# A change to a kernel

A Trainium2 kernel in raw Bass. Each change is traced through the code before it is run; then its result is given, and at the end why.

## The inputs

The reference program's inputs, by name, type and shape:

~~~text
L0_attn_x: float32 [4, 1024, 256]
L0_attn_w_attn: float32 [768, 256]
L0_attn_w_proj: float32 [256, 256]
L0_ffn_gate_w: float32 [8, 256]
L0_ffn_gate_b: float32 [8]
L0_ffn_expert_bias: float32 [8]
L0_ffn_w1: float32 [8, 256, 1024]
L0_ffn_b1: float32 [8, 1024]
L0_ffn_w2: float32 [8, 1024, 256]
L0_ffn_b2: float32 [8, 256]
~~~

## The kernel

This version passes the check below. Parts that the changes do not touch are left out, as marked.

~~~python
from contextlib import ExitStack
import concourse.bass as bass
from concourse import mybir
F32 = mybir.dt.float32
F16 = mybir.dt.float16
BF16 = mybir.dt.bfloat16
I32 = mybir.dt.int32
ALU = mybir.AluOpType
ACT = mybir.ActivationFunctionType
X_AX = mybir.AxisListType.X
AX_XY = mybir.AxisListType.XY
B, T, D = 4, 1024, 256
NT = B * T
NC = NT // 128
CPB = T // 128
H = 16
E = 8
F = 1024
NS = NT // 128 + E - 1
XSH = 10
R = 8
LAG = 12
NR = 8
# ... lines 24 to 31 stand in the diff
class Count:
    def __init__(self, sem):
        self.sem, self.n = sem, 0
    def up(self):
        self.n += 1
        return self.sem
def on(c):
    return 0 <= c < NC
def n_inter(c):
# ... lines 41 to 47 stand in the diff
            return ctx.enter_context(nc.sbuf_tensor(name, shape, dt))
        def sem(name):
            return ctx.enter_context(nc.semaphore(name))
        PSS = {i: ctx.enter_context(nc.psum_tensor(f"ps{i}", [128, 1024 if i == 3 else 512], F32))
               for i in (0, 1, 2, 3, 5, 6, 7)}
        PS = [PSS[i][:, 0:512] if i != 4 else PSS[3][:, 512:1024] for i in range(8)]
        W = sb("W", [128, E * 8192], F16)
        ST = sb("ST", [128, 4096], F32)
        CT = sb("CT", [128, C_N], F32)
        XR = [sb(f"XR{i}", [128, 512], F32) for i in range(R)]
        xT = [sb(f"xT{i}", [128, 512], F16) for i in range(2)]
        WA = sb("WA", [128, 2, 2, 776], F16)
        AR = sb("AR", [128, 8960], F32)
        L = sb("L", [128, NC, E], F32)
# ... lines 62 to 78 left out
        BMD = sb("BMD", [8, 9], F32)
        EM = sb("EM", [128, E, 2], F32)
        EB = sb("EB", [128, E], F32)
        EH = sb("EH", [128, E], I32)
        SC = sb("SC", [128, E, 2], I32)
        SB = sb("SB", [128, E], I32)
        TAs = sb("TAs", [128, E, 2], I32)
        ni = sb("ni", [128, 4], I32)
        SV = sb("SV", [128, 2], I32)
        def ar(a, n, dt=F32):
            v = AR[:, a:a + n]
            return v if dt == F32 else v.bitcast(dt)
        def cc(a, n, p=128):
# ... lines 92 to 98 stand in the diff
        YT1 = ar(5632, 512)
        Y32 = ar(6144, 256)
# ... lines 101 to 107 stand in the diff
        SQ = ar(1552, 776, BF16).rearrange("p (k n) -> p k n", k=2)
        ONF = ar(3200, 128)
        ON2 = ar(1888, 128)[0:2, :]
        TRI = ar(3328, 128)
        ID32 = cc(C_ID, 128)
        PSC = [PS[i] for i in (2, 3, 4, 7)]
        PMX = PS[1][0:2, 264:392]
        PMA = PS[1][:, 392:394]
        PBX = PS[7][0:8, 0:128]
# ... lines 117 to 123 stand in the diff
        RST = RT[:, 0:D_N]
        TT = RT[:, 72:144]
        TTC = TT.rearrange("p (e c) -> p e c", e=E)
        OX = RT[:, 144:180].bitcast(BF16)
        OXC = OX.rearrange("p (e c) -> p e c", e=E)
        OA = RT[:, 180:308].bitcast(BF16).rearrange("p (c e) -> p c e", e=E)
        R1, R2 = (RT[:, o:o + 64].rearrange("p (c e) -> p c e", e=E) for o in (308, 372))
        M1 = RT[:, 436:444]
        RO, KS, OB = (RT[:, 444 + 32 * i:476 + 32 * i] for i in range(3))
        PL, KT = (RT[:, 540 + 16 * i:556 + 16 * i].bitcast(F16) for i in range(2))
        NSF, CSF, NX, GBS = (RT[:, 572 + 8 * i:580 + 8 * i] for i in range(4))
        BAS = RT[:, 604:608].bitcast(BF16)
        C16 = VA[:, 0:D_N16 // 2].bitcast(F16)
# ... lines 137 to 141 left out
        PRK = PS[1][:, 400:472].rearrange("p (e c) -> p e c", e=E)
        WAF = WA[:, :, :, :].rearrange("p l k n -> p (l k n)")
        GE = WAF[:, 1248:1248 + 14 * 5 * NP].bitcast(F32).rearrange("p (s e) -> p s e", e=7)
        ESF, ESP = (WAF[:, o:o + 10 * NP].bitcast(F32) for o in (1810, 1890))
        IDZ, IDP = (WAF[:, o:o + 2 * NS].bitcast(F32) for o in (1970, 2050))
        PKF = WAF[:, 2130:2130 + 2 * NP].bitcast(F32)
        AO = [t[:, :].bitcast(F16).rearrange("p (n c) -> p n c", c=8) for t in XR[0:4]]
        wt = cc(C_WT, 8)
        NG = 6
        XG = [ar(o, 512) for o in (0, 512, 1024, 1536, 7168, 7680)]
        B2 = ar(2048, 2048)
        OUT = [ar(4096 + i * 256, 256) for i in range(3)]
        RB = [ar(4864 + i * 256, 256) for i in range(3)]
        es, ids = (ar(6656 + i * NS, NS, I32) for i in range(2))
        pk = ar(6656 + 2 * NS, NP, I32)
        XT16 = [ar(6144 + i * 256, 256, F16) for i in range(2)]
# ... lines 158 to 160 left out
        PT = PS[6][:, 0:256].bitcast(F16)
# ... lines 162 to 164 left out
        def bc(ap, n):
            return ap.rearrange("p (c o) -> p c o", o=1).broadcast_to((128, ap.shape[1], n))
        def bm(ap, n):
            return ap.rearrange("p (o c) -> p o c", o=1).broadcast_to((128, n, ap.shape[1]))
        def quarter(n):
            return (w1, w2)[n % 8 // 4][n // 8][:, n % 4 * 512:n % 4 * 512 + 512]
# ... lines 171 to 182 left out
        def eights(p, first):
            g = (p - first) // 8
            return g if (p - first) % 8 == 0 and 0 <= g < NC // 8 else None
        def new_quarters(p):
            if p < NC:
                return range(max(2 * (p - 5), 0), max(2 * (p - 4), 0))
            return range(min(2 * (NC - 5) + 3 * (p - NC), NW), min(2 * (NC - 5) + 3 * (p - NC) + 3, NW))
        def experts(engine, tile, unit, s, n):
            n = min(n, NS - s)
            _, v = nc.values_load_multi_w_load_instructions(
                tile[0:1, s:s + n], engines=(engine,), min_val=0, max_val=(E - 1) * unit,
                skip_runtime_bounds_check_because="a slot's expert is a sum of E - 1 comparisons, each 0 or 1")
            return {s + i: v[i] for i in range(n)}
# ... lines 196 to 201 stand in the diff
        d_ws = [sem(f"d_ws{i}") for i in range(4)]
        d_gat = [sem(f"d_gat{i}") for i in range(NG)]
        d_sca = [sem(f"d_sca{i}") for i in range(3)]
        p_ones, p_id, p_one16, p_tri, p_v32 = (sem(n) for n in ("p_ones", "p_id", "p_one16", "p_tri", "p_v32"))
        t_bmx, v_bmd, t_bma, v_eb1 = (sem(n) for n in ("t_bmx", "v_bmd", "t_bma", "v_eb1"))
        v_sq, a_sq, t_sq, v_sv, a_wa, v_wa, v_bm = (sem(n) for n in ("v_sq", "a_sq", "t_sq", "v_sv", "a_wa", "v_wa", "v_bm"))
        names = ("sums", "na", "nn", "nb", "xh", "xl", "xt", "xTc", "qk", "relu", "exp", "phi", "km", "sc", "pv", "ktr", "kt",
                 "vg", "vh", "lg", "in", "st", "t32", "y1", "yt1", "y", "yt2", "y2", "pr", "res")
        S = {n: sem(f"s_{n}") for n in names}
        s_ = [sem(f"s_s{i}") for i in range(4)]
        v_wmx, a_wsc, a_whi, p_wlo = (sem(n) for n in ("v_wmx", "a_wsc", "a_whi", "p_wlo"))
        v_mx, t_mx, v_mm, t_mxa, v_sc, v_ffn = (sem(n) for n in ("v_mx", "t_mx", "v_mm", "t_mxa", "v_sc", "v_ffn"))
        p_tt, p_carry, v_ro, p_pl = (sem(n) for n in ("p_tt", "p_carry", "v_ro", "p_pl"))
# ... lines 215 to 220 left out
        def sync(e):
            def load_x(c):
                if c >= R:
                    e.wait_ge(d_scr[c % R], 16 * (c // R))
                e.dma_start(XR[c % R][:, 256:512], xr[c * 128:(c + 1) * 128, :]).then_inc(d_x[c % R], 16)
            def load_max(n):
                if n >= 4:
                    e.wait_ge(v_wmx, n - 3)
                e.dma_start(staged(n, 0), quarter(n)).then_inc(d_wm[n % 4], 16)
            def load_split(n):
                if n >= 4:
                    e.wait_ge(p_wlo, n - 3)
                e.dma_start(staged(n, 1), quarter(n)).then_inc(d_ws[n % 4], 16)
            load_x(0)
            load_x(1)
            for k in range(2):
# ... lines 237 to 242 stand in the diff
            for n in range(4):
                load_max(n)
            for c in range(2, 4):
                load_x(c)
            e.dma_start(WPF, wp).then_inc(d_wp, 16)
            for c in range(4, R):
                load_x(c)
            for n in range(4):
                load_split(n)
            for p in range(NC + 5):
                c = p - 5
                if on(c):
# ... lines 255 to 259 left out
                if p == 2:
                    e.wait_ge(v_wa, 2)
                    e.dma_start(RST, cst2).then_inc(d_cst2, 16)
                if p == NC:
                    e.wait_ge(v_wmx, NW)
                    e.dma_start(C16, cst3).then_inc(d_c16, 16)
# ... lines 266 to 268 left out
                if on(c) and c + R < NC:
                    load_x(c + R)
            e.dma_start(B2, b2).then_inc(d_b2, 16)
        def tensor(e):
            e.wait_ge(p_one16, 1)
            for k in range(2):
# ... lines 275 to 278 left out
                for i in range(2):
                    a = e.matmul(PS[3 + i][:, 0:388], one16[:, :], SQ[:, k, i * 388:(i + 1) * 388],
                                 start=(k == 0), stop=(k == 1))
            a.then_inc(t_sq, 1)
            def xt(c):
# ... lines 284 to 286 left out
                if c >= 1:
                    e.wait_ge(S["phi"], c)
# ... lines 289 to 293 left out
            def qk(c):
                e.wait_ge(S["xTc"], c + 1)
                if c == 0:
                    e.wait_ge(v_wa, 1)
                if c >= 1:
                    e.wait_ge(S["kt"], c)
                for j in range(4):
                    n = 0
                    for k in range(2):
                        for xl_, wl in ((0, 0), (1, 0), (0, 1)):
                            n += 1
                            a = e.matmul(PS[0][:, j * 128:(j + 1) * 128], WA[:, wl, k, j * 128:(j + 1) * 128],
                                         x_part(c, xl_, k), start=(n == 1), stop=(n == 6))
                a.then_inc(S["qk"], 1)
            def vg(c):
                if c == 0:
                    e.wait_ge(v_wa, 2)
                if c >= 1:
                    e.wait_ge(S["lg"], c)
                    e.wait_ge(S["vh"], c)
                if (c + 1) // 4 >= 1:
                    e.wait_ge(v_sc, 3 * ((c + 1) // 4))
                if eights(c + 1, 13) in (0, 1, 2):
                    e.wait_ge(v_own, eights(c + 1, 13) + 1)
                n = 0
                for k in range(2):
                    for xl_, wl in ((0, 0), (0, 1), (1, 0)):
                        n += 1
                        a = e.matmul(PS[1][:, 0:264], x_part(c, xl_, k), WA[:, wl, k, 512:776],
                                     start=(n == 1), stop=(n == 6))
                a.then_inc(S["vg"], 1)
# ... lines 325 to 331 stand in the diff
                if c == 0:
                    e.wait_ge(v_sv, 1)
                    e.wait_ge(v_eb1, 1)
                else:
                    for r in range(4):
                        e.wait_ge(s_[r], c)
                if c >= 2:
                    e.wait_ge(S["res"], c - 1)
# ... lines 340 to 359 stand in the diff
                if c >= 1:
                    e.wait_ge(S["y1"], c)
                for i in range(2):
                    e.wait_ge(s_[2 * i], c + 1)
                    e.wait_ge(s_[2 * i + 1], c + 1)
                    for g in range(2):
                        for t in range(2):
                            for o in range(2):
                                j, b = 2 * g + i, 2 * t + o
# ... lines 369 to 375 stand in the diff
                    return
                e.wait_ge(S["kt"], c + 1)
                e.wait_ge(S["vh"], c + 1)
# ... lines 379 to 387 stand in the diff
                if c == 0:
                    e.wait_ge(v_eb1, 1)
                e.wait_ge(s_[0], min(c + 2, NC))
# ... lines 391 to 397 stand in the diff
                for k in range(2):
                    a = e.transpose(PS[2][:, k * 128:(k + 1) * 128], Y32[:, k * 128:(k + 1) * 128], ID32)
                a.then_inc(S["yt2"], 1)
            def pr(c):
                e.wait_ge(S["y2"], c + 1)
                if c == 0:
                    e.wait_ge(d_wp, 16)
                for k in range(2):
                    a = e.matmul(PS[2][:, 256:512], YT2[:, k * 128:(k + 1) * 128], WPF[:, k, :],
                                 start=(k == 0), stop=(k == 1))
                a.then_inc(S["pr"], 1)
            def place(g):
# ... lines 410 to 412 left out
                n = min(8 * g + 12, NC)
# ... lines 414 to 418 left out
            def mx(p):
# ... lines 420 to 422 left out
                e.wait_ge(v_mx, ex + 1)
                e.wait_ge(S["vh"], min(p - 1, NC))
                e.wait_ge(S["lg"], min(p - 1, NC))
                e.transpose(PMX, MX[:, ex, :], ID32).then_inc(t_mx, 1)
            def mxa(p):
                if p % 4 or not 1 <= p // 4 <= E:
                    return
                ex = p // 4 - 1
                e.wait_ge(v_mm, ex + 1)
                if ex == 0:
                    e.wait_ge(p_ones, 2)
                e.matmul(PMA, ON2, MMD[:, ex, :], start=True, stop=True).then_inc(t_mxa, 1)
# ... lines 435 to 441 stand in the diff
                    xt(p - 1)
                mx(p)
                if eights(p, 13) in (0, 1, 2):
                    place(eights(p, 13))
                if p == NC + 2:
                    place(3)
                if p == 2:
                    e.wait_ge(v_bmd, 1)
                    e.wait_ge(p_ones, 1)
# ... lines 451 to 458 stand in the diff
                if on(p - 4):
                    yt2(p - 4)
                if on(p - 1):
                    vg(p - 1)
                if on(p - 4):
# ... lines 464 to 469 stand in the diff
            e.wait_ge(v_eq, 1)
            for c in range(NC):
                if c % 8 == 0:
                    e.wait_ge(v_ao, c // 8 + 1)
                a = e.matmul(PS[1][:, 0:NS], AO[c // 8][:, :, c % 8], EQS[:, :, c], start=(c == 0), stop=(c == NC - 1))
            a.then_inc(t_ids, 1)
            def tx(s):
                e.wait_ge(d_gat[s % NG], 16 * (s // NG + 1))
                x16 = XG[s % NG][:, 0:256].bitcast(F16)
                for i in range(4):
                    a = e.transpose(PT[:, i * 128:(i + 1) * 128], x16[:, i * 128:(i + 1) * 128], id16[:, :])
                a.then_inc(t_tx, 1)
# ... lines 482 to 491 left out
            def g1(s, f):
                h = 2 * s + f // 4
                dst = PS[h % 4][:, (f % 4) * 128:(f % 4 + 1) * 128]
# ... lines 495 to 508 left out
            def g2(s, f):
# ... lines 510 to 513 left out
                for src, w in ((HH, 512), (HL2, 256)):
                    a = e.matmul(PS[4 + s % 2][:, 0:w], src[h % 4][:, fs], W[:, off:off + 57344 + w][:, bass.ds(place_of(s), w)],
                                 start=(f == 0 and w == 512), stop=(f == 7), skip_group_check=True)
# ... lines 517 to 533 left out
        def vector(e):
# ... lines 535 to 564 left out
            e.tensor_scalar(ni[:, 0:1], nv[:, 1:2].bitcast(I32), -0.5, 204.5 * 2 ** 23,
                            ALU.mult, ALU.add).then_inc(dv.up(), 1)
# ... lines 567 to 569 left out
            e.tensor_scalar(SV[:, 1:2], SV[:, 0:1], -1.0, 244.0 * 2 ** 23, ALU.mult, ALU.add).then_inc(v_sv, 1)
            for i, n in enumerate((slice(0, 512), slice(512, 776))):
                e.wait_ge(a_wa, i + 1)
                e.scalar_tensor_tensor(WA[:, 1, :, n], WF[:, :, n], sv(0), WA[:, 0, :, n],
                                       ALU.mult, ALU.subtract).then_inc(v_wa, 1)
            e.wait_ge(d_small, 48)
            e.tensor_reduce(BM[:, :], B1[:, :, :], X_AX, ALU.max, apply_absolute_value=True).then_inc(v_bm, 1)
            def largest_b1():
                e.wait_ge(t_bmx, 1)
                e.tensor_reduce(BMD[:, 8:9], PBX, X_AX, ALU.max).then_inc(dv.up(), 1)
                e.wait_ge(dv.sem, dv.n)
                e.tensor_scalar(BMD[:, 0:8], cc(C_ID, 8, 8), BMD[:, 8:9], None, ALU.mult).then_inc(v_bmd, 1)
            def exponent_b1():
                e.wait_ge(t_bma, 1)
                e.tensor_scalar(EB[:, :], PBA, 2.0 ** -47, 2.0 ** 113, ALU.max, ALU.min).then_inc(v_eb1, 1)
                e.wait_ge(v_eb1, 1)
                e.tensor_scalar(EB[:, :].bitcast(I32), EB[:, :].bitcast(I32), EXP, None,
                                ALU.bitwise_and).then_inc(dv.up(), 1)
                e.wait_ge(dv.sem, dv.n)
                e.tensor_scalar(EB[:, :].bitcast(I32), EB[:, :].bitcast(I32), float(1 << 23), None,
                                ALU.add).then_inc(dv.up(), 1)
# ... lines 591 to 597 stand in the diff
                    e.wait_ge(S["pv"], c)
                e.tensor_tensor(S32[r].rearrange("p (b n) -> p b n", b=4),
                                PSC[r][:, :].rearrange("p (b n) -> p b n", b=4), msk, ALU.mult).then_inc(s_[r], 1)
            def t32(c):
                if c % CPB == CPB - 1:
                    return
# ... lines 604 to 615 stand in the diff
                e.wait_ge(dv.sem, dv.n)
                if c >= 1:
                    e.wait_ge(S["yt2"], c)
                e.tensor_tensor(Y32.rearrange("p (h e) -> p h e", h=16), o[:, :, 0:16],
                                d.broadcast_to((128, 16, 16)), ALU.mult).then_inc(S["y"], 1)
            def res(c):
                xb = XR[c % R]
                e.wait_ge(S["pr"], c + 1)
                e.tensor_tensor(xb[:, 256:512], PS[2][:, 256:512], xb[:, 256:512], ALU.add).then_inc(S["res"], 1)
            def w_max(n):
                if n >= NW:
                    return
                ex = n // 8
# ... lines 629 to 634 left out
            def largest(p):
# ... lines 636 to 641 left out
                e.tensor_scalar(MMD[:, p // 4 - 1, :], cc(C_ID, 2, 2), m, None, ALU.mult).then_inc(v_mm, 1)
            def scale(p):
# ... lines 644 to 652 left out
                e.tensor_scalar(SC[:, ex, :], m.bitcast(I32), -1.0, 268.0 * 2 ** 23,
                                ALU.mult, ALU.add).then_inc(v_sc, 1)
            def scales_ffn():
                m, u = EM[:, :, :].bitcast(I32), float(1 << 23)
                e.wait_ge(v_sc, 3 * E)
                e.tensor_scalar(m, SC[:, :, :], -1.0, 268 * u, ALU.mult, ALU.add).then_inc(dv.up(), 1)
                e.wait_ge(dv.sem, dv.n)
                e.scalar_tensor_tensor(EH[:, :], m[:, :, 0], 9 * u, EB[:, :].bitcast(I32),
                                       ALU.add, ALU.max).then_inc(dv.up(), 1)
                e.wait_ge(dv.sem, dv.n)
                e.tensor_scalar(SB[:, :], EH[:, :], -1.0, 268 * u, ALU.mult, ALU.add)
                e.scalar_tensor_tensor(TAs[:, :, 0], m[:, :, 0], 117 * u, EH[:, :], ALU.add, ALU.subtract)
                e.scalar_tensor_tensor(TAs[:, :, 1], m[:, :, 1], -155 * u, EH[:, :], ALU.add,
                                       ALU.add).then_inc(dv.up(), 1)
                e.wait_ge(dv.sem, dv.n)
                e.tensor_scalar(TAs[:, :, :], TAs[:, :, :], u, 254 * u, ALU.max, ALU.min)
                e.tensor_tensor(B1S[:, :].rearrange("p (x f) -> p x f", x=E), B1[:, :, :],
                                SB[:, :].bitcast(F32).rearrange("p (x o) -> p x o", o=1).broadcast_to((128, E, 8)),
                                ALU.mult).then_inc(v_ffn, 1)
            def pick_a(g):
                if g == 0:
                    e.wait_ge(d_cst2, 16)
                    e.tensor_tensor(GBS, GBE[:, 0, :], GBE[:, 1, :], ALU.add).then_inc(dv.up(), 1)
                    e.wait_ge(dv.sem, dv.n)
                e.wait_ge(S["lg"], 8 * g + 8)
                e.tensor_tensor(R1, L[:, 8 * g:8 * g + 8, :], bm(GBS, 8), ALU.add).then_inc(dv.up(), 1)
                e.wait_ge(dv.sem, dv.n)
                e.tensor_reduce(M1, R1, X_AX, ALU.max).then_inc(dv.up(), 1)
            def pick_b():
# ... lines 682 to 684 left out
                e.tensor_tensor(R1, R1, wt.rearrange("p (o e) -> p o e", o=1).broadcast_to((128, 8, E)),
                                ALU.mult).then_inc(dv.up(), 1)
            def pick_c(g):
# ... lines 688 to 690 left out
                e.tensor_tensor(OA[:, 8 * g:8 * g + 8, :], bc(M1, E),
                                wt.rearrange("p (o e) -> p o e", o=1).broadcast_to((128, 8, E)),
                                ALU.is_equal).then_inc(v_o16, 1)
            def ahead(g):
# ... lines 695 to 704 left out
                e.tensor_tensor_scan(OX, RST, TT, 0.0, ALU.mult, ALU.add).then_inc(v_ox, 1)
            def bases():
                e.wait_ge(t_rk, 4)
                e.tensor_scalar(NX, PRK[:, :, 8], 63.5, 1.0 / 128, ALU.add, ALU.mult).then_inc(dv.up(), 1)
                e.wait_ge(dv.sem, dv.n)
                e.tensor_scalar(NSF, NX, RND, RND, ALU.add, ALU.subtract).then_inc(dv.up(), 1)
                e.wait_ge(dv.sem, dv.n)
                e.tensor_tensor_scan(CSF, cc(C_ONE, 8), NSF, 0.0, ALU.mult, ALU.add).then_inc(dv.up(), 1)
# ... lines 713 to 719 left out
            def own_sum(g):
                e.wait_ge(v_own, g + 1)
                e.tensor_reduce(RO[:, 8 * g:8 * g + 8], R2, X_AX, ALU.add).then_inc(v_ro, 1)
            def own_slot(g):
                ro, ks, ob = (t[:, 8 * g:8 * g + 8] for t in (RO, KS, OB))
                e.wait_ge(v_ro, g + 1)
                e.tensor_scalar(ob, ro, -63.5, 1.0 / 128, ALU.add, ALU.mult).then_inc(dv.up(), 1)
                e.wait_ge(dv.sem, dv.n)
                e.tensor_scalar(ks, ob, RND, RND, ALU.add, ALU.subtract).then_inc(dv.up(), 1)
                e.wait_ge(dv.sem, dv.n)
                e.scalar_tensor_tensor(PL[:, 8 * g:8 * g + 8], ks, -128.0, ro, ALU.mult, ALU.add).then_inc(dv.up(), 1)
# ... lines 731 to 744 left out
            def places(g):
                e.wait_ge(d_scr[g], 16 * (NC // R))
# ... lines 747 to 752 left out
            def first_slots():
                e.wait_ge(v_wmx, NW)
                e.tensor_tensor(RB8, OA, bm(BAS, NC), ALU.mult).then_inc(dv.up(), 1)
                e.wait_ge(dv.sem, dv.n)
                e.tensor_reduce(OB, RB8, X_AX, ALU.add).then_inc(dv.up(), 1)
                e.wait_ge(dv.sem, dv.n)
                e.wait_ge(p_pl, 3)
                e.tensor_tensor(KT, KS, OB, ALU.add).then_inc(dv.up(), 1)
# ... lines 761 to 765 left out
            for p in range(NC + 3):
                if on(p - 2):
                    phi(p - 2)
                if p == 2:
                    largest_b1()
                if on(p - 3):
                    s_mask(p - 3, 0)
                    s_mask(p - 3, 1)
                largest(p)
                if eights(p, 13) in (0, 1, 2):
                    own(eights(p, 13))
                if on(p - 4):
                    y(p - 4)
                scale(p)
# ... lines 780 to 786 stand in the diff
                if p == 2:
                    exponent_b1()
                route(p)
                if p == NC + 1:
                    pick_a(3)
                    pick_b()
                    pick_c(3)
                if p == NC + 2:
                    bases()
                if on(p - 4):
                    res(p - 4)
                if on(p + 2):
# ... lines 799 to 801 left out
                if p == NC + 1:
# ... lines 803 to 805 left out
                if p == NC + 2:
# ... lines 807 to 810 left out
            y(NC - 1)
            to_slots()
            res(NC - 1)
            places(2)
            places(3)
            e.tensor_tensor(GE, bc(cc(C_SL, 5 * NP), 7), bm(CSF[:, 0:7], 5 * NP), ALU.is_ge).then_inc(dv.up(), 1)
            e.wait_ge(dv.sem, dv.n)
            e.tensor_reduce(ESF, GE, X_AX, ALU.add).then_inc(dv.up(), 1)
            e.wait_ge(t_ids, 1)
            pid = PS[1][:, 0:NS]
# ... lines 821 to 824 left out
            e.scalar_tensor_tensor(ids[:, :], pid, 2048.0, IDP, ALU.add, ALU.subtract).then_inc(v_ids, 1)
            e.tensor_tensor(ESP, ESF, cc(C_PK, 5 * NP), ALU.mult).then_inc(dv.up(), 1)
            e.wait_ge(dv.sem, dv.n)
            e.tensor_reduce(PKF, ESP.rearrange("p (j i) -> p j i", i=5), X_AX, ALU.add).then_inc(dv.up(), 1)
# ... lines 829 to 836 left out
            def bias(s, q):
# ... lines 838 to 843 left out
                b = B1S[:, bass.ds(at[s] * 8 + 4 * q, 4)].rearrange("p (f o) -> p f o", o=1).broadcast_to((128, 4, 128))
                e.scalar_tensor_tensor(H32[h % 2].rearrange("p (f n) -> p f n", f=4),
                                       PS[h % 4][:, :].rearrange("p (f n) -> p f n", f=4),
                                       TAs[:, :, 0][:, bass.ds(at[s], 1)].bitcast(F32), b,
                                       ALU.mult, ALU.add).then_inc(v_h, 1)
# ... lines 849 to 856 left out
            def rest(s):
# ... lines 858 to 862 left out
                e.tensor_tensor(RB[s % 3], XG[s % NG][:, 256:512], B2[:, bass.ds(at[s] * 256, 256)],
                                ALU.add).then_inc(v_rb, 1)
            def add_up(s):
# ... lines 866 to 870 left out
                e.scalar_tensor_tensor(OUT[s % 3], PS[4 + s % 2][:, 0:256], ta, RB[s % 3],
                                       ALU.mult, ALU.add).then_inc(dv.up(), 1)
                e.wait_ge(dv.sem, dv.n)
                e.scalar_tensor_tensor(OUT[s % 3], PS[4 + s % 2][:, 256:512], ta, OUT[s % 3],
                                       ALU.mult, ALU.add).then_inc(v_out, 1)
# ... lines 876 to 888 left out
        def scalar(e):
            e.wait_ge(d_wall[1], 16)
            e.activation(SQ[:, 1], WF[:, 1], ACT.Square).then_inc(a_sq, 1)
            def wa_hi(n):
                e.activation(WA[:, 0, :, n], WF[:, :, n], ACT.Copy, scale=sv(0)).then_inc(a_wa, 1)
            def xh(c):
                e.wait_ge(S["nb"], c + 1)
                e.activation(X16[c % R][:, 0:256], XN, ACT.Copy).then_inc(S["xh"], 1)
            def xTc(c):
                e.wait_ge(S["xt"], c + 1)
                if c >= 2:
                    e.wait_ge(S["vg"], c - 1)
# ... lines 901 to 911 stand in the diff
            def kt(c):
                e.wait_ge(S["ktr"], c + 1)
                e.wait_ge(S["xt"], min(c + 2, NC))
                if n_state(c - 2) > 0:
                    e.wait_ge(S["st"], n_state(c - 2))
                e.activation(KT32[c % 2], PS[0][:, 0:256], ACT.Copy).then_inc(S["kt"], 1)
            def vh(c):
                e.wait_ge(S["vg"], c + 1)
                if c == 0:
# ... lines 921 to 926 stand in the diff
                e.activation(L[:, c, :], PS[1][:, 256:264], ACT.Copy, scale=sv(1)).then_inc(S["lg"], 1)
            def y1(c):
                e.wait_ge(S["pv"], c + 1)
                if c >= 1:
                    e.wait_ge(S["yt1"], c)
                e.activation(YT1, PS[5][:, :], ACT.Copy).then_inc(S["y1"], 1)
            def y2(c):
                e.wait_ge(S["yt2"], c + 1)
                if c >= 1:
                    e.wait_ge(S["pr"], c)
                e.activation(YT2, PS[2][:, 0:256], ACT.Copy).then_inc(S["y2"], 1)
            def w_hi(n):
# ... lines 939 to 943 left out
            def w_scale(n):
# ... lines 945 to 949 left out
                e.activation(src, src, ACT.Copy,
                             scale=SC[:, n // 8, n % 8 // 4:n % 8 // 4 + 1].bitcast(F32)).then_inc(a_wsc, 1)
            for p in range(NC + 5):
                if on(p - 4):
                    y1(p - 4)
                if on(p - 2):
# ... lines 956 to 960 left out
                if on(p - 2):
                    kt(p - 2)
                if on(p - 1):
# ... lines 964 to 971 left out
                if on(p - 4):
                    y2(p - 4)
                if on(p):
# ... lines 975 to 978 left out
                if on(p - 1):
                    if p == 1:
                        e.wait_ge(v_sv, 2)
                    relu(p - 1)
# ... lines 983 to 988 left out
            def high(h):
# ... lines 990 to 995 left out
                e.activation(HH[h % 4], H32[h % 2], ACT.Relu).then_inc(a_hh, 1)
# ... lines 997 to 1002 left out
        def gpsimd(e):
            e.memset(one16[:, :], 1.0).then_inc(p_one16, 1)
            e.memset(ONF, 1.0).then_inc(p_ones, 1)
            def root(c, step):
# ... lines 1007 to 1013 left out
                e.tensor_scalar(nr[:, :], nr[:, :], -0.5 * m, 1.5 * m, ALU.mult, ALU.add).then_inc(po.up(), 1)
# ... lines 1015 to 1017 left out
            def nn_begin(c):
# ... lines 1019 to 1022 left out
                e.tensor_scalar(r_[:, 1], mv[:, c % 4 - 1:c % 4 + 1, 1], 1e-5, None, ALU.add).then_inc(po.up(), 1)
                e.wait_ge(po.sem, po.n)
                e.tensor_scalar(r_[:, 0].bitcast(I32), r_[:, 1].bitcast(I32), -0.5, float(0x5f3759df),
                                ALU.mult, ALU.add).then_inc(po.up(), 1)
                root(c, 0)
            def nn_end(c):
                root(c, 1)
                root(c, 2)
            def xl(c):
                e.wait_ge(S["xh"], c + 1)
                x16 = X16[c % R]
                e.tensor_tensor(x16[:, 256:512], XN, x16[:, 0:256], ALU.subtract).then_inc(S["xl"], 1)
            def km(c):
# ... lines 1036 to 1042 stand in the diff
                    e.wait_ge(d_cst2, 16)
                    e.memset(TTC[:, :, 0:1], 0.0)
                else:
                    e.wait_ge(v_ox, g)
                e.wait_ge(v_o16, g + 1)
                e.tensor_copy(TTC[:, :, 1:9], OA[:, 8 * g:8 * g + 8, :].rearrange("p c e -> p e c")).then_inc(p_tt, 1)
            def carry(g):
                e.wait_ge(v_ox, g + 1)
                e.tensor_copy(TTC[:, :, 0:1], OXC[:, :, 8:9]).then_inc(p_carry, 1)
            def own_slot(g):
                ro, ks, ob = (t[:, 8 * g:8 * g + 8] for t in (RO, KS, OB))
                e.wait_ge(v_ro, g + 1)
                e.tensor_scalar(ob, ro, -63.5, 1.0 / 128, ALU.add, ALU.mult).then_inc(po.up(), 1)
                e.wait_ge(po.sem, po.n)
                e.tensor_scalar(ks, ob, RND, RND, ALU.add, ALU.subtract).then_inc(po.up(), 1)
# ... lines 1058 to 1060 left out
                e.tensor_tensor(PL[:, 8 * g:8 * g + 8], ob, ro, ALU.add).then_inc(p_pl, 1)
            def w_lo(n):
                if not 0 <= n < NW:
                    return
                src, hi, lo_ = weights(n)
                e.wait_ge(a_whi, n + 1)
                e.tensor_tensor(lo_, src, hi, ALU.subtract).then_inc(p_wlo, 1)
            nn_begin(1)
            for p in range(NC + 5):
                if p == 0:
                    nn_end(1)
                    e.wait_ge(d_cst, 16)
                    e.tensor_copy(id16[:, :], cc(C_ID, 128)).then_inc(p_id, 1)
# ... lines 1074 to 1081 stand in the diff
                    e.tensor_copy(tri16[:, :], TRI).then_inc(p_tri, 1)
                if on(p - 2):
                    km(p - 2)
                if on(p) and p % 2 == 0 and p > 0:
                    nn_end(p + 1)
                if eights(p, 12) in (0, 1, 2):
                    counts(eights(p, 12))
                q = list(new_quarters(p))
                for n in q[:1]:
                    w_lo(n)
                if on(p):
                    xl(p)
                for n in q[1:]:
                    w_lo(n)
                if eights(p, 13) in (0, 1, 2):
                    carry(eights(p, 13))
                if eights(p, 14) in (0, 1, 2):
                    own_slot(eights(p, 14))
# ... lines 1100 to 1105 stand in the diff
            for c in range(NC - R, NC):
                e.wait_ge(d_scr[c % R], 16 * (c // R + 1))
            e.wait_ge(v_ids, 1)
            def gather(s):
                if s == 2:
                    e.wait_ge(v_es, 1)
                    for i in (2, 3):
                        e.memset(XG[i], 0.0).then_inc(p_xg0, 1)
                    e.wait_ge(p_xg0, NG)
                if s >= NG:
                    e.wait_ge(v_rb, s - NG + 1)
                    e.wait_ge(t_tx, s - NG + 1)
                e.indirect_dma_start(XG[s % NG], None, scr, bass.IndirectOffsetOnAxis(ids[:, s:s + 1], 0),
# ... lines 1119 to 1139 left out
def kernel(**inputs):
    import numpy as np
# ... lines 1142 to 1145 left out
    x = np.ascontiguousarray(inputs["L0_attn_x"])
    wall = np.concatenate([inputs["L0_attn_w_attn"], inputs[p + "gate_w"]], 0)
    wall = np.ascontiguousarray(wall.T.reshape(2, 128, 776).transpose(1, 0, 2))
    wp = np.ascontiguousarray(np.asarray(inputs["L0_attn_w_proj"]).T.reshape(2, 128, 256).transpose(1, 0, 2))
    gb = np.ascontiguousarray(np.broadcast_to(np.asarray(inputs[p + "gate_b"])[None], (128, E)))
    eb = np.ascontiguousarray(np.broadcast_to(np.asarray(inputs[p + "expert_bias"])[None], (128, E)))
    w1 = np.ascontiguousarray(np.asarray(inputs[p + "w1"]).reshape(E, 2, 128, F).transpose(0, 2, 1, 3)
                              .reshape(E, 128, 2048))
    w2 = np.ascontiguousarray(np.asarray(inputs[p + "w2"]).reshape(E, 8, 128, D).transpose(0, 2, 1, 3)
                              .reshape(E, 128, 2048))
    b1 = np.ascontiguousarray(np.asarray(inputs[p + "b1"]).reshape(E, 8, 128).transpose(2, 0, 1))
    b2 = np.ascontiguousarray(np.broadcast_to(np.asarray(inputs[p + "b2"]).reshape(1, E * D), (128, E * D)))
    i = np.arange(128)
    cst = np.zeros((128, C_N), np.float32)
# ... lines 1160 to 1166 stand in the diff
    cst[:, C_PK:C_PK + 5 * NP] = (8 ** (np.arange(5 * NP) % 5))[None]
    cst2 = np.ascontiguousarray(np.broadcast_to((np.arange(72) % 9 != 0).astype(np.float32)[None], (128, D_N)))
    cst3 = np.zeros((128, D_N16), np.float16)
    cst3[:, D_P:D_P + 1024] = (np.arange(1024) // 8)[None]
    cst3[:, D_SL:D_SL + 32 * NS] = (np.arange(32 * NS) // 32)[None]
    t = np.arange(32)[None] * 128 + i[:, None]
# ... lines 1173 to 1182 stand in the diff
    program(nc, *args)
    r = _run(nc, [arrays], core_ids=[0])
    return r.results[0]["out_0"]
~~~

## The check

Each version is built for the chip and then run in the instruction-level simulator with its race detector on. The run must end, and the outputs must be finite and agree with the reference within bounds. A version can fail by a data race, a semaphore race, a deadlock, NaN or inf, wrong values, a read of memory that it has not written, or a refusal by the build. The simulator fills memory that was never written with NaN and refuses most reads of bytes that still belong to an earlier tile.

## Change 1, to the kernel above

~~~diff
--- before.py
+++ after.py
@@ -24,8 +24,8 @@
 NP = (NS + 4) // 5
 NW = 8 * E
 EXP = 255 << 23
-C_ID, C_MASK, C_ME, C_MH, C_ONE, C_WT, C_SL, C_PK, C_T, C_N = (
-    0, 128, 256, 258, 266, 274, 282, 282 + 5 * NP, 282 + 10 * NP, 283 + 10 * NP)
+C_ID, C_MASK, C_ME, C_ONE, C_WT, C_SL, C_PK, C_T, C_N = (
+    0, 128, 256, 258, 266, 274, 274 + 5 * NP, 274 + 10 * NP, 275 + 10 * NP)
 D_N = 72
 D_P, D_SL, D_ID, D_N16 = (0, 1024, 1024 + 32 * NS, 1056 + 32 * NS)
 RND = float(3 << 22)
@@ -41,7 +41,7 @@
     return c - c // CPB
 def n_state(c):
     return c + 1 - (c + 1) // CPB
-def program(nc, x, wall, wp, gb, eb, w1, b1, w2, b2, cst, cst2, cst3, tri, out):
+def program(nc, x, wall, wp, gb, eb, w1, b1, w2, b2, cst, cst2, cst3, tri, cmh, out):
     ctx = ExitStack()
     with ctx:
         def sb(name, shape, dt):
@@ -92,7 +92,10 @@
             return CT[0:p, a:a + n]
         def sv(i):
             return SV[:, i:i + 1].bitcast(F32)
-        QK = [ar(512 * i, 512) for i in range(2)]
+        QT = [ar(256 * i, 256) for i in range(3)]
+        KK = [ar(768, 256), ar(1632, 256)]
+        QK = [ar(256 * (i % 3), 2 * ((768, 1632)[i % 2] - 256 * (i % 3))).rearrange("p (s n) -> p s n", s=2)[:, :, 0:256]
+              for i in range(6)]
         QM = [ar(2048 + 512 * i, 512).rearrange("p (g o n) -> p g o n", g=2, o=2) for i in range(2)]
         S32 = [ar(3072 + 512 * i, 512) for i in range(4)]
         KT32 = [ar(5120 + 256 * i, 256) for i in range(2)]
@@ -101,7 +104,7 @@
         YT2 = ar(6400, 256)
         XN = ar(6656, 256)
         V32 = [ar(6912 + 512 * i, 512).rearrange("p (h e) -> p h e", h=16) for i in range(2)]
-        T32 = ar(7936, 512).rearrange("p (g h e) -> p g h e", g=2, h=8)
+        T32 = ar(7936, 272).rearrange("p (g h e) -> p g h e", g=2, h=8)
         WPF = ar(8448, 512).rearrange("p (k n) -> p k n", k=2)
         X16 = [t[:, 0:256].bitcast(F16) for t in XR]
         WF = ar(0, 1552).rearrange("p (k n) -> p k n", k=2)
@@ -117,7 +120,8 @@
         PBA = PS[7][:, 128:136]
         PX = PS[0][:, 256:512].bitcast(F16)
         msk = cc(C_MASK, 128).rearrange("p (o n) -> p o n", o=1).broadcast_to((128, 4, 128))
-        mh = cc(C_MH, 8).rearrange("p (o h z) -> p o h z", o=1, z=1).broadcast_to((128, 2, 8, 17))
+        MH = ar(8208, 136)
+        mh = MH.rearrange("p (o b n) -> p o b n", o=1, b=4).broadcast_to((128, 2, 4, 34))
         par = cc(C_ME, 2).rearrange("p (g o n) -> p g o n", g=1, n=1).broadcast_to((128, 2, 2, 128))
         VA = ST[:, 0:2048]
         RT = ar(1024, 1024)
@@ -196,6 +200,7 @@
         d_x = [sem(f"d_x{i}") for i in range(R)]
         d_scr = [sem(f"d_scr{i}") for i in range(R)]
         d_wall = [sem(f"d_wall{k}") for k in range(2)]
+        d_mh = sem("d_mh")
         d_wp, d_cst, d_tri, d_small, d_cst2, d_b2 = (
             sem(n) for n in ("d_wp", "d_cst", "d_tri", "d_small", "d_cst2", "d_b2"))
         d_wm = [sem(f"d_wm{i}") for i in range(4)]
@@ -237,6 +242,7 @@
                 e.dma_start(WF[:, k, :], wall[:, k, :]).then_inc(d_wall[k], 16)
             e.dma_start(CT[:, :], cst).then_inc(d_cst, 16)
             e.dma_start(TRI, tri).then_inc(d_tri, 16)
+            e.dma_start(MH, cmh).then_inc(d_mh, 16)
             e.dma_start(GBE[:, 0, :], gb).then_inc(d_small, 16)
             e.dma_start(GBE[:, 1, :], eb).then_inc(d_small, 16)
             e.dma_start(B1[:, :, :], b1).then_inc(d_small, 16)
@@ -325,7 +331,7 @@
             def ktr(c):
                 e.wait_ge(S["phi"], c + 1)
                 for g in range(2):
-                    a = e.transpose(PS[0][:, g * 128:(g + 1) * 128], QK[c % 2][:, 256 + g * 128:384 + g * 128], ID32)
+                    a = e.transpose(PS[0][:, g * 128:(g + 1) * 128], KK[c % 2][:, g * 128:(g + 1) * 128], ID32)
                 a.then_inc(S["ktr"], 1)
             def scores(c):
                 e.wait_ge(S["km"], c + 1)
@@ -340,20 +346,17 @@
                 for g in range(2):
                     for r in range(4):
                         rows = slice(32 * r, 32 * r + 32)
-                        a = e.matmul(PSC[r][:, g * 256:(g + 1) * 256], QK[c % 2][rows, 256 + g * 128:384 + g * 128],
+                        a = e.matmul(PSC[r][:, g * 256:(g + 1) * 256], KK[c % 2][rows, g * 128:(g + 1) * 128],
                                      QM[c % 2][rows, g], start=True, stop=True)
                 a.then_inc(S["sc"], 1)
             def inter(c):
                 if c % CPB == 0:
                     return
                 e.wait_ge(S["t32"], n_state(c - 1))
-                e.wait_ge(S["y1"], c)
                 for g in range(2):
-                    for i in range(2):
-                        j = 2 * g + i
-                        a = e.matmul(PS[5][:, j * 128:(j + 1) * 128], T32[:, g, 4 * i:4 * i + 4, :],
-                                     QK[c % 2][:, g * 128:(g + 1) * 128], start=(j == 0), stop=True,
-                                     skip_group_check=True)
+                    a = e.matmul(PS[2][:, g * 256:(g + 1) * 256].rearrange("p (h e) -> p h e", h=8)[:, :, 0:17],
+                                 QT[c % 3][:, g * 128:(g + 1) * 128], T32[:, g], start=False, stop=True,
+                                 skip_group_check=True)
                 a.then_inc(S["in"], 1)
             def pv(c):
                 e.wait_ge(S["vh"], c + 1)
@@ -369,7 +372,7 @@
                                 a = e.matmul(PS[5][32 * b:32 * b + 32, j * 128:(j + 1) * 128],
                                              V32[c % 2][:, 8 * g + 4 * i + b, :],
                                              S32[2 * i + t][:, (2 * g + o) * 128:(2 * g + o + 1) * 128],
-                                             start=(c % CPB == 0 and j == 0), stop=True, skip_group_check=True)
+                                             start=(j == 0), stop=True, skip_group_check=True)
                 a.then_inc(S["pv"], 1)
             def st(c):
                 if c % CPB == CPB - 1:
@@ -379,9 +382,12 @@
                 if n_state(c) > 1:
                     e.wait_ge(S["t32"], n_state(c) - 1)
                 for g in range(2):
-                    a = e.matmul(PS[6][:, g * 136:(g + 1) * 136], KT32[c % 2][:, g * 128:(g + 1) * 128],
-                                 V32[c % 2][:, 8 * g:8 * g + 8, 0:17], start=(c % CPB == 0 and g == 0),
-                                 stop=True, skip_group_check=True)
+                    for b in range(4):
+                        h = 8 * g + 2 * b
+                        a = e.matmul(PS[6][32 * b:32 * b + 32, g * 34:(g + 1) * 34],
+                                     KT32[c % 2][:, g * 128 + 32 * b:g * 128 + 32 * b + 32],
+                                     V32[c % 2][:, h:h + 2, 0:17], start=(c % CPB == 0 and g == 0),
+                                     stop=True, skip_group_check=True)
                 a.then_inc(S["st"], 1)
             def yt1(c):
                 e.wait_ge(S["y1"], c + 1)
@@ -391,7 +397,8 @@
                 if c >= 1:
                     e.wait_ge(S["res"], c)
                 for j in range(4):
-                    a = e.transpose(PS[2][:, j * 128:(j + 1) * 128], YT1[:, j * 128:(j + 1) * 128], ID32)
+                    a = e.matmul(PS[2][:, j * 128:(j + 1) * 128], YT1[:, j * 128:(j + 1) * 128], ID32, start=(j == 0),
+                                 stop=True, is_transpose=True, skip_group_check=True)
                 a.then_inc(S["yt1"], 1)
             def yt2(c):
                 e.wait_ge(S["y"], c + 1)
@@ -435,7 +442,6 @@
             for p in range(NC + 5):
                 if on(p - 3):
                     scores(p - 3)
-                    st(p - 3)
                 if on(p - 2):
                     ktr(p - 2)
                 if on(p - 1):
@@ -451,8 +457,7 @@
                     e.matmul(PBA, ONF[0:8, :], BMD[:, 0:8], start=True, stop=True).then_inc(t_bma, 1)
                 if on(p - 4):
                     yt1(p - 4)
-                if on(p - 3):
-                    inter(p - 3)
+                    inter(p - 4)
                 mxa(p)
                 if on(p - 1):
                     qk(p - 1)
@@ -464,6 +469,7 @@
                     pr(p - 4)
                 if on(p - 3):
                     pv(p - 3)
+                    st(p - 3)
                 if p == 1:
                     e.wait_ge(v_bm, 1)
                     e.transpose(PBX, BM[:, :], ID32).then_inc(t_bmx, 1)
@@ -591,7 +597,7 @@
                 e.wait_ge(dv.sem, dv.n)
             def phi(c):
                 e.wait_ge(S["exp"], c + 1)
-                e.scalar_tensor_tensor(QK[c % 2], PS[0][:, :], 1.0, QK[c % 2], ALU.min, ALU.add).then_inc(S["phi"], 1)
+                e.scalar_tensor_tensor(QK[c % 6], PS[0][:, :].rearrange("p (s n) -> p s n", s=2), 1.0, QK[c % 6], ALU.min, ALU.add).then_inc(S["phi"], 1)
             def s_mask(c, r):
                 e.wait_ge(S["sc"], c + 1)
                 if c >= 1:
@@ -604,12 +610,17 @@
                 e.wait_ge(S["st"], n_state(c))
                 if n_inter(c) > 0:
                     e.wait_ge(S["in"], n_inter(c))
-                e.tensor_tensor(T32[:, :, :, 0:17], PS[6][:, 0:272].rearrange("p (g h e) -> p g h e", g=2, h=8),
+                if c == 0:
+                    e.wait_ge(d_mh, 16)
+                e.tensor_tensor(T32.rearrange("p g (b h) e -> p g b (h e)", b=4),
+                                PS[6][:, 0:68].rearrange("p (g o n) -> p g o n", g=2, o=1).broadcast_to((128, 2, 4, 34)),
                                 mh, ALU.mult).then_inc(S["t32"], 1)
             def y(c):
                 o = PS[2][:, :].rearrange("p (h e) -> p h e", h=16)
                 d = DN[:, :].rearrange("p (h o) -> p h o", o=1)
                 e.wait_ge(S["yt1"], c + 1)
+                if n_inter(c) > 0:
+                    e.wait_ge(S["in"], n_inter(c))
                 e.tensor_scalar(d, o[:, :, 16:17], 1e-6, None, ALU.add).then_inc(dv.up(), 1)
                 e.wait_ge(dv.sem, dv.n)
                 e.reciprocal(DN[:, :], DN[:, :]).then_inc(dv.up(), 1)
@@ -780,7 +791,8 @@
                 if on(p - 3):
                     s_mask(p - 3, 2)
                     s_mask(p - 3, 3)
-                    t32(p - 3)
+                if on(p - 4):
+                    t32(p - 4)
                 if on(p) and p > 0:
                     nb(p)
                 w_max(2 * p)
@@ -901,11 +913,13 @@
                 e.activation(xT[c % 2][:, :], PX, ACT.Copy).then_inc(S["xTc"], 1)
             def relu(c):
                 e.wait_ge(S["qk"], c + 1)
+                if c == 0:
+                    e.wait_ge(v_wa, 2)
                 if c >= 2:
                     e.wait_ge(S["sc"], c - 1)
-                if n_inter(c - 2) > 0:
-                    e.wait_ge(S["in"], n_inter(c - 2))
-                e.activation(QK[c % 2], PS[0][:, :], ACT.Relu, scale=sv(1)).then_inc(S["relu"], 1)
+                if n_inter(c - 3) > 0:
+                    e.wait_ge(S["in"], n_inter(c - 3))
+                e.activation(QK[c % 6], PS[0][:, :].rearrange("p (s n) -> p s n", s=2), ACT.Relu, scale=sv(1)).then_inc(S["relu"], 1)
             def exp(c):
                 e.wait_ge(S["relu"], c + 1)
                 e.activation(PS[0][:, :], PS[0][:, :], ACT.Exp, scale=sv(1)).then_inc(S["exp"], 1)
@@ -921,6 +935,7 @@
                     e.wait_ge(p_v32, 1)
                 if c >= 2:
                     e.wait_ge(S["pv"], c - 1)
+                    e.wait_ge(S["st"], n_state(c - 2))
                 e.activation(V32[c % 2][:, :, 0:16], PS[1][:, 0:256].rearrange("p (h e) -> p h e", h=16), ACT.Copy,
                              scale=sv(1)).then_inc(S["vh"], 1)
             def lg(c):
@@ -1036,7 +1051,7 @@
                 e.wait_ge(S["phi"], c + 1)
                 if c >= 2:
                     e.wait_ge(S["sc"], c - 1)
-                q = QK[c % 2][:, 0:256].rearrange("p (g o n) -> p g o n", g=2, o=1).broadcast_to((128, 2, 2, 128))
+                q = QT[c % 3].rearrange("p (g o n) -> p g o n", g=2, o=1).broadcast_to((128, 2, 2, 128))
                 e.tensor_tensor(QM[c % 2], q, par, ALU.mult).then_inc(S["km"], 1)
             def counts(g):
                 if g == 0:
@@ -1074,8 +1089,8 @@
                 if p == 1:
                     for v in V32:
                         e.memset(v[:, :, 16:17], 1.0)
-                        e.memset(v[:, :, 17:32], 0.0)
-                    e.memset(T32[:, :, :, :], 0.0).then_inc(p_v32, 1)
+                        a = e.memset(v[:, :, 17:32], 0.0)
+                    a.then_inc(p_v32, 1)
                     e.wait_ge(t_sq, 1)
                     e.memset(ON2, 1.0).then_inc(p_ones, 1)
                     e.wait_ge(d_tri, 16)
@@ -1100,6 +1115,7 @@
                 if on(p + 2) and p % 2:
                     nn_begin(p + 2)
             e.wait_ge(S["pv"], NC)
+            e.wait_ge(S["in"], n_inter(NC - 1))
             for i in (0, 1, 4, 5):
                 e.memset(XG[i], 0.0).then_inc(p_xg0, 1)
             e.wait_ge(p_xg0, 4)
@@ -1160,7 +1176,6 @@
     cst[:, C_ID:C_ID + 128] = np.eye(128)
     cst[:, C_MASK:C_MASK + 128] = i[None, :] >= i[:, None]
     cst[:, C_ME:C_ME + 2] = (i[:, None] // 16 % 2) == np.arange(2)[None]
-    cst[:, C_MH:C_MH + 8] = (i[:, None] // 16) == np.arange(8)[None]
     cst[:, C_ONE:C_ONE + 8] = 1.0
     cst[:, C_WT:C_WT + 8] = 8 - np.arange(8)[None]
     cst[:, C_SL:C_SL + 5 * NP] = np.arange(5 * NP)[None]
@@ -1173,10 +1188,11 @@
     cst3[:, D_ID:D_ID + 32] = np.where(t < 2048, t - 2048, t - 2047)
     tri = (i[:, None] < i[None, :]).astype(np.float32)
     cst[:, C_T] = i
+    cmh = ((i[:, None] // 16) == np.arange(136)[None] // 17).astype(np.float32)
     nc = _bacc.Bacc("TRN2", target_bir_lowering=False, num_devices=1)
     arrays, args = {}, []
     for name, a in (("x", x), ("wall", wall), ("wp", wp), ("gb", gb), ("eb", eb), ("w1", w1), ("b1", b1),
-                    ("w2", w2), ("b2", b2), ("cst", cst), ("cst2", cst2), ("cst3", cst3), ("tri", tri)):
+                    ("w2", w2), ("b2", b2), ("cst", cst), ("cst2", cst2), ("cst3", cst3), ("tri", tri), ("cmh", cmh)):
         arrays[f"in_{name}"] = a
         args.append(nc.dram_tensor(f"in_{name}", a.shape, _mybir.dt.from_np(a.dtype), kind="ExternalInput").ap())
     args.append(nc.dram_tensor("out_0", (B, T, D), _mybir.dt.float32, kind="ExternalOutput").ap())
~~~

### Trace

1. Hunks in order.
   - Constants: `C_MH` goes and later offsets drop by 8.
   - `program` gains `cmh`.
   - `QK` becomes `QT` (3), `KK` (2) and six two-piece views.
   - `T32` shrinks to 272 columns. `MH` is new at AR 8208.
   - New semaphore `d_mh` and its DMA.
   - `ktr` and `scores` read `KK`.
   - `inter` now writes PS[2] with `start=False`, reading `QT` and `T32`. `pv` starts at `j == 0` for every chunk.
   - `st` uses four column tiles in PS[6][:, 0:68]. `yt1` becomes explicit transposing matmuls with one start.
   - PE order: `inter(p - 4)` follows `yt1`, and `st` follows `pv`. On Vector, `phi`, `t32` and `y` change, and `t32` moves to p-4.
   - Scalar: `relu` and `vh` waits. GpSimd: `km`, the memsets, and one tail wait.
   - Host: `cmh` array.

2. Constants and arguments. NS = 39 and NP = 8. C_ONE is 258..266, C_WT 266..274, C_SL 274..314, C_PK 314..354, C_T 354, C_N 355. They are contiguous. `("tri", tri), ("cmh", cmh)` and then `out` match the signature. `cmh` is [128, 136], the width of `MH`.

3. Views. For i=0: base 0, KK 768, n=768, pieces 0 and 768. i=1: 256 and 1632. i=2: 512 and 768. i=3: 0 and 1632. i=4: 256 and 768. i=5: 512 and 1632. So `QK[c % 6]` is always `QT[c % 3]` plus `KK[c % 2]`. The longest view ends at 3264 of 8960. Relu, phi and PS[0] all have shape [128, 2, 256].

4. Do the new places collide? KK[1] is 1632..1888. RT starts at 1024 and its last printed part, `BAS`, ends at RT+608 = 1632. ON2 starts at 1888. SQ spans 1552..2328, but its reader is the PE's `t_sq` group, before `qk`, which relu awaits. T32 is 7936..8208, MH 8208..8344, WPF from 8448. Lines 137 to 141, 158 to 160 and 162 to 164 are left out, so unseen views such as `RB8` remain unknown.

5. WF under KK[0]. WF[:, 0, 512:776] includes 768..776, read by the second `v_wa` instruction. Relu(0) writes 768..1024. The added `if c == 0: e.wait_ge(v_wa, 2)` orders it. Could it hang? `v_wa` 2 needs the second `wa_hi`, whose call is left out. Vector needs `a_wa` 2 before its loop, hence before phi(0) at p=2. The call's exact place against relu(0) is not printed. `xh` and `wa_hi` fit the left-out `if on(p)` block before relu, but that is not proof.

6. Reuse of Q and K. Relu(c) overwrites QT of c-3 and KK of c-2. `S["sc"] >= c - 1` covers scores(c-2), and ktr(c-2) was issued earlier on the PE, where matmuls complete in order. Scores also waits km. `S["in"] >= n_inter(c - 3)` covers inter(c-3): relu(4) waits 1, which is inter(1); relu(12) waits n_inter(9)=8, and inters 1..7 and 9 make 8. On the PE at iteration p, inter(p-4) precedes qk(p-1), so relu(p-1) makes no cycle.

7. State maths. KT32 columns g*128+32b..+32 hold heads 8g+2b and +1; output lands in partitions 32b..32b+32, columns g*34..+34. T32[p, g, b, n] = PS6[p, g*34+n] * MH[p, 34b+n], and MH is 1 where p//16 == (34b+n)//17, that is head 2b+n//17. This is the wanted block diagonal. All 272 elements are written, so the removed memset is not missed, and all four quadrants of PS[6] are written before the read.

8. Bits in PS[6]. At c%8==0, g=0 starts once in each of four quadrants. The Trainium skill's PSUM page says first_mm clears the bank only in written quadrants, so each start clears its own, and g=1 finds clear bits and overwrites. Later chunks accumulate. In pv, j==0 is visited first for b=0..3, one start per quadrant, with j=2, 1, 3 after. PS[5] is wholly replaced.

9. PS[2] accumulation. Does `inter` find set bits? yt1 j=0 clears the bank over 128 partitions; j=1..3 without start overwrite clear columns. The same page records that an fp32 transpose sets bits, unlike narrow ones, and these are fp32. So inter adds. Head layout: PS[5] row 32b+e, block j becomes column 32*(4j+b)+e; inter writes g*256+32h+e for e<17, with token rows from QT as stationary. The denominator, column 16, is included. Operands agree: lhsT [128,128], rhs [128,8,17], output [128,8,17] inside one bank.

10. Who reads PS[2] around it? yt1(c) waits `s_[0]` c+2 and `res` c. y(c) waits yt1 and n_inter(c), so no Vector read meets inter. For c=8 there is no inter, and n_inter(8)=7 is already met.

11. T32 and PS[6] handshakes. inter(1) waits t32 1. inter(9) waits n_state(8)=8: t32(0..6) plus t32(8) is 8. t32(c) waits st n_state(c) and inter(c); t32(8) waits in 7, inter(7), the last reader. st(8) waits t32 7, which is t32(6). First t32 waits `d_mh` 16.

12. Cycle check, p=10. PE: scores(7), ktr(8), xt(9), yt1(6), inter(6), qk(9), yt2(6), vg(9), pr(6), pv(7), no st(7). Inter(6) needs t32(5), Vector p=9. At p=9 st(6) needs t32(5); t32(5) needs inter(5), earlier in the PE's p=9, and st(5) from p=8. y(5), before t32(5), needs yt1(5), whose s_mask(6,0) precedes it on Vector. No loop closes. kt(c) waits st(c-2), at PE iteration c+1, one before it is needed.

13. V32 reuse. The moved st now follows pv, so pv's count alone would not cover it; `e.wait_ge(S["st"], n_state(c - 2))` does. `mx(p)` waits vh p-1, i.e. vh(p-2), which needs st(p-4) of the PE's previous iteration at the latest. V32's ones and pads: `a` is the last of four memsets, with one increment. Each Q7 core works its share in order, so completion of the last covers the earlier ones on every core.

14. Tail. Vector ends at p=34 with t32(30); y(31) comes after, waiting in 28. PE does inter(31) at p=35, the 28th. GpSimd zeroes XG[0] (QT[1], read by inter(31)) and XG[5] 7680..8192 (over T32) only after `S["in"]` 28. V32's last st(30) precedes pv(31) on the PE. XG[3] over KK[1] comes later still. All held.

15. Legality. t32's Vector op has one PSUM input, three free dims and fp32 output. Relu writes SBUF with a strided pair. fp32 column tiles at 0/32/64/96 fit the array rules. One more semaphore stays under the 256 on the core, of which some are reserved, in the printed count.

16. Weighing. No fault was found in printed lines. The riskiest new access is inter's accumulation onto transposed data in PS[2], closed by `start=(j == 0)` in yt1 and by y's wait on `S["in"]`. Remaining doubt: the unseen `wa_hi` calls and views. A pass is the forecast.

Verdict before the run: it passes the check (chance of passing: 84 in 100).

### Result

The version passed the check. It also gave the right result on a Trainium2 chip.

## Why change 1 passed

A near version failed with a data race:

~~~text
RaceCondition: Single-core race (core 0)
WRITE(AR) without proper synchronization with prior op READ(AR) which is PE instruction #137, but this WRITE is only synchronized with PE instructions through #136.
Prior Instruction I-223 :  PE Matmult wait:S[s_vh]>=1 out=[dt.float32@ps6_set:[[512, 32], [1, 34]]] in=[dt.float32@AR_set+6912:[[8960, 128], [32, 2], [1, 17]], dt.float32@AR_set+5120:[[8960, 128], [1, 32]]] start_tensor_calc=True stop_tensor_calc=True tile_size=(128, 32) tile_position=(0, 0) 
[cut]
~~~

From that version to this one:

~~~diff
--- before.py
+++ after.py
@@ -398,5 +398,6 @@
                     e.wait_ge(S["res"], c)
                 for j in range(4):
-                    a = e.transpose(PS[2][:, j * 128:(j + 1) * 128], YT1[:, j * 128:(j + 1) * 128], ID32)
+                    a = e.matmul(PS[2][:, j * 128:(j + 1) * 128], YT1[:, j * 128:(j + 1) * 128], ID32, start=(j == 0),
+                                 stop=True, is_transpose=True, skip_group_check=True)
                 a.then_inc(S["yt1"], 1)
             def yt2(c):
@@ -935,4 +936,5 @@
                 if c >= 2:
                     e.wait_ge(S["pv"], c - 1)
+                    e.wait_ge(S["st"], n_state(c - 2))
                 e.activation(V32[c % 2][:, :, 0:16], PS[1][:, 0:256].rearrange("p (h e) -> p h e", h=16), ACT.Copy,
                              scale=sv(1)).then_inc(S["vh"], 1)
@@ -1114,4 +1116,5 @@
                     nn_begin(p + 2)
             e.wait_ge(S["pv"], NC)
+            e.wait_ge(S["in"], n_inter(NC - 1))
             for i in (0, 1, 4, 5):
                 e.memset(XG[i], 0.0).then_inc(p_xg0, 1)
~~~

The easiest break was the reuse of `V32`. The passing kernel issued `st(p - 3)` right after `scores(p - 3)`, ahead of `pv(p - 3)`. TensorE matmuls complete in program order (skill page on TensorE), so `e.wait_ge(S["pv"], c - 1)` in `vh` also covered the reads of `st(c - 2)`. Now `st` follows `pv`.

At c=2, `vh` writes `V32[0]` once pv reaches 1, while `st(0)` may still read it. `kt(2)` does wait for st, but Scalar issues it after `vh(2)`, so it gives no cover. `e.wait_ge(S["st"], n_state(c - 2))`, here 1, closes the gap.

The near version lacked that line. Its message names PE #137: output in ps6, inputs at `AR_set+6912` (`V32[0]`) and `AR_set+5120` (`KT32[0]`), with the write synchronized only through #136. The writer is cut; it is likely `vh(2)`, and #136 likely the last matmul of `pv(0)`. The rule, that a write must wait for the earlier read, comes from the message.

Two other places differ, and no run shows either alone. `start=(j == 0)` keeps the bits of all four blocks set, so `inter` with `start=False` adds. The tail wait on `S["in"]`, 28, holds the memsets of `XG` behind `inter(31)`.

The trace in hindsight. The forecast was right. Step 13 decided it: with st moved behind pv, "pv's count alone would not cover it", and it quoted the wait that does. The near version's message bears this out. Steps 9 and 14 closed the other two differing places. Steps 4 and 5 rested partly on left-out lines: the unseen views, and the place of the `wa_hi` calls against relu(0). The pass settles both for the simulated schedule, and the chip run gave the right result.

To carry over. When a matmul group is moved behind another on the TensorE queue, recheck every buffer it reads: a writer that waits only for the other group's semaphore was covered by the old order and no longer is; a wait on the moved group itself, or on a matmul group issued after it, covers it again.
